# A change to a kernel

A Trainium2 kernel in raw Bass. Each change is traced through the code before it is run; then its result is given, and at the end why.

## The inputs

From the reference program:

~~~python
kernel_name = 'mk_vit_tower_d1_tok_img1024_r4_d2c3ae'
~~~

The reference program's inputs, by name, type and shape:

~~~text
x: float32 [16, 3, 96, 96]
L0_tok_W1: float32 [768, 256]
L0_tok_b1: float32 [256]
L0_tok_W2: float32 [256, 256]
L0_tok_b2: float32 [256]
L0_attn_w_norm_in: float32 [256]
L0_attn_w_norm_out: float32 [256]
L0_attn_router_w1: float32 [256, 128]
L0_attn_router_w2: float32 [128, 3]
L0_attn_router_b2: float32 [3]
L0_attn_ttt_w1: float32 [256, 64]
L0_attn_ttt_b1: float32 [64]
L0_attn_ttt_w2: float32 [64, 32]
L0_attn_ttt_b2: float32 [32]
L0_attn_lambdas: float32 [8]
L0_attn_slr_wq1: float32 [256, 32]
L0_attn_slr_wq2: float32 [256, 32]
L0_attn_slr_wk1: float32 [256, 32]
L0_attn_slr_wk2: float32 [256, 32]
L0_attn_slr_wv: float32 [256, 32]
L0_attn_slr_wo: float32 [32, 256]
L0_attn_slr_lam: float32 []
L0_attn_landmarks: float32 [64, 256]
L0_attn_mix_w: float32 [512, 256]
L0_attn_bus_compress: float32 [256, 128]
L0_attn_bus_expand: float32 [128, 256]
L0_attn_bus_publish: float32 [128, 128]
L0_ffn_W_fc: float32 [1024, 256]
L0_ffn_W_proj: float32 [256, 1024]
~~~

## The kernel

This version passes the check below. Parts that the changes do not touch are left out, as marked.

~~~python
from contextlib import ExitStack
import numpy as np
import concourse.bass as bass
from concourse import mybir
ALU = mybir.AluOpType
ACT = mybir.ActivationFunctionType
F32 = mybir.dt.float32
F32R = mybir.dt.float32r
AX = mybir.AxisListType
P = 128
D = 256
DF = D // P
B = 16
GRID = 6
S = GRID * GRID
T = B * S
PATCH = 16
KP = 3 * PATCH * PATCH // P
DH = 32
SLOTS = 64
BUS = 128
F = 1024
MF = F // P
PAIR = 2 * S
NPAIR = B // 2
HALF = 64
HEADS = 8
# ... lines 28 to 33 stand in the diff
G_TOKENS = tuple(n * S for n in G_IMAGES)
G_AT = (0, G_TOKENS[0])
NG = len(G_IMAGES)
NB = max(G_IMAGES)
NT = sum(G_TILES)
GT = max(G_TOKENS)
TILES = [(g, G_AT[g] + j * (G_TOKENS[g] // G_TILES[g]), G_TOKENS[g] // G_TILES[g])
         for g in range(NG) for j in range(G_TILES[g])]
TILES_OF = [[t for t, tile in enumerate(TILES) if tile[0] == g] for g in range(NG)]
# ... lines 43 to 45 left out
WC = 512
# ... lines 47 to 80 left out
def build(nc, v_d, pw0_d, pw1_d, a_d, b_d, c_d, f_d, p_d, out_d):
    thresholds = spike_thresholds()
    ctx = ExitStack()
    with ctx:
        def sb(name, shape, dtype=F32):
            return ctx.enter_context(nc.sbuf_tensor(name, shape, dtype))
# ... lines 87 to 95 left out
        def patches_of(x, k, g):
            at = k * W0 + D if g == 0 else KP * W0 + k * G_TOKENS[1]
# ... lines 98 to 104 left out
        wf = pw[:, 0:DF * F]
        wp = pw[:, DF * F:DF * F + MF * D]
        wf_hi, wf_lo = sb("wf_hi", [P, DF * F], F32R), sb("wf_lo", [P, DF * F], F32R)
        wp_hi, wp_lo = sb("wp_hi", [P, MF * D], F32R), sb("wp_lo", [P, MF * D], F32R)
# ... lines 109 to 118 left out
        mix = wc[:, 0:BUS_AT].rearrange("p (k n) -> p k n", k=2 * DF)
        compress_t = wc[:, BUS_AT:BUS_AT + D]
        publish_t = wc[:, BUS_AT + D:BUS_AT + D + BUS]
# ... lines 122 to 128 stand in the diff
        var_scale = sb("var_scale", [P, 2])
        var_shift = sb("var_shift", [P, 2])
        lam_scan = sb("lam_scan", [P, DF, GT])
# ... lines 132 to 139 left out
        ve = sb("ve", [P, NT, 2])
        rs = sb("rs", [P, NT, 2])
        nm = sb("nm", [P, NT, 2])
        xhat = sb("xhat", [P, NT, D])
        xT = sb("xT", [P, DF, T])
        a = sb("a", [P, NT, D])
# ... lines 146 to 152 stand in the diff
        vs = sb("vs", [PAIR, NPAIR, DH])
        route = sb("route", [P, DF, B])
        rhid, rexp, rden, rrec = (sb(n, [P, B]) for n in ("rhid", "rexp", "rden", "rrec"))
# ... lines 156 to 173 left out
        arc_m = sb("arc_m", [NB, NG])
        arc_b = sb("arc_b", [NB, NG])
        arc_e = sb("arc_e", [NB, NG, SLOTS])
        arc_s = sb("arc_s", [NB, NG])
        arc_r = sb("arc_r", [NB, NG])
# ... lines 179 to 202 stand in the diff
        XT_BANKS = [6, 0, 4, 0, 0]
        H_BANKS = [4, 5, 4, 2, 3]
        def ps_h(t):
            return bank[H_BANKS[t]][:, 0:D]
        def ps_xt(t, f):
            if t in TILES_OF[0]:
# ... lines 209 to 214 left out
        ps_bus = bank[1][:, :].rearrange("p (f n) -> p f n", f=DF)
# ... lines 216 to 224 left out
        def ps_arc(g):
            return bank[4][0:G_IMAGES[g], 0:SLOTS]
        def ps_arct(g):
            return bank[4][0:SLOTS, SLOTS:SLOTS + G_IMAGES[g]]
        PT = [[(0, PAIRS_OF[0][0:3]), (1, PAIRS_OF[0][3:])], [(1, PAIRS_OF[1])]]
        def ps_pt(b, n):
# ... lines 231 to 252 stand in the diff
            t, _, cols, b_ = Y_PARTS[i]
            return bank[b_][0:TILES[t][2], 0:cols]
        names = """v_in warm_ready out2_ready row_ready row_taken a_in b_in c_in f_in p_in const_zero
        const_ready pad_ready lam_ready mixs_ready rw2b_ready w1lo_ready pwhi_ready pwlo_ready
        wfhi_ready wflo_ready wphi_ready wplo_ready z_ready hidden_ready h_ready h0_ready
        stats_ready mv_ready ve_ready rs_ready nm_ready xhat_ready a_ready xt_ready xt_act xt_dve
        lw_ready pe_ready bus_ready lw_taken pe_taken bus_taken qk_ready q_taken k_taken v_ready
        v_taken route_ready r_ready rexp_ready rden_ready rrec_ready rhid_ready lg_ready lg_added
        lg_max lg_shift lg_exp lg_sum lg_gsum lg_rec gate_ready pfull_ready s_ready smax_ready
        sh_ready se_ready ssum_ready srec_ready sfac_ready neg_ready sp_ready probs_ready pt_ready
        pt_taken c_ready c_taken arc_ready arcm_ready arcb_ready arce_ready arcr_ready arcp_ready
# ... lines 264 to 270 stand in the diff
        K1 = KP // 2
        G1 = KP * W0
# ... lines 273 to 276 left out
        def _(sp_):
# ... lines 278 to 288 left out
            sp_.dma_start(wf[:, :], f_d).then_inc(s["f_in"], 16)
            sp_.dma_start(wp[:, :], p_d).then_inc(s["p_in"], 16)
            for i, (t, c0, cols, _) in enumerate(Y_PARTS):
                _, t0, n = TILES[t]
                sp_.wait_ge(s["result_ready"], i + 1)
                sp_.dma_start(out_d[t0:t0 + n, c0:c0 + cols], result[0:n, t, c0:c0 + cols]).then_inc(s["out_sem"], 16)
            sp_.wait_ge(s["out_sem"], 16 * len(Y_PARTS))
        @block.gpsimd
        def _(pool):
            g_ = nc.gpsimd
            g_.memset(warm[:, :], 0.5).then_inc(s["warm_ready"], 1)
            g_.memset(loaded[:, :], 0.0).then_inc(s["warm_ready"], 1)
            for k in range(KP):
                pool.wait_ge(s["pwhi_ready"], k + 1)
                g_.tensor_tensor(pw_lo[:, k * W0:k * W0 + D], pw[:, k * W0:k * W0 + D],
# ... lines 304 to 310 stand in the diff
            g_.memset(var_shift[:, 0:1], EPS_LN).then_inc(s["const_ready"], 1)
            g_.memset(var_shift[:, 1:2], EPS_RMS * EPS_LN).then_inc(s["const_ready"], 1)
            pool.wait_ge(s["const_zero"], 3)
            g_.affine_select(out=ident[:, :], in_=ident[:, :], compare_op=ALU.not_equal, fill=1.0,
                             base=0, pattern=[[-1, P]], channel_multiplier=1).then_inc(s["const_ready"], 1)
            for g in range(NG):
                t_, n_ = TILES_OF[g][0], TILES[TILES_OF[g][0]][2]
                part = image_sum[:, t_:t_ + G_TILES[g], :]
# ... lines 319 to 325 stand in the diff
                t_, n_ = TILES_OF[g][0], TILES[TILES_OF[g][0]][2]
                part = image_sum[:, t_:t_ + G_TILES[g], :]
# ... lines 328 to 334 stand in the diff
                g_.tensor_copy(lam_scan[:, f, :], lam[:, f:f + 1].to_broadcast([P, GT])).then_inc(s["lam_ready"], 1)
            def ln_power(t):
                n = TILES[t][2]
                pool.wait_ge(s["ve_ready"], t + 1)
                g_.tensor_tensor(rs[0:n, t, :], ve[0:n, t, :], minus_half[0:n, :], ALU.pow).then_inc(s["rs_ready"], 1)
            def rms_power(t):
                n = TILES[t][2]
                pool.wait_ge(s["rve_ready"], t + 1)
                g_.tensor_tensor(rr[0:n, t:t + 1], rve[0:n, t:t + 1], minus_half[0:n, 0:1],
                                 ALU.pow).then_inc(s["rr_ready"], 1)
            def add_residual(t):
                n = TILES[t][2]
                pool.wait_ge(s["out2_ready"], t + 1)
# ... lines 348 to 354 stand in the diff
                pool.wait_ge(hi_ready, c + 1)
                at = slice(c * WC, (c + 1) * WC)
                g_.tensor_tensor(lo[:, at], w[:, at], hi[:, at].bitcast(F32), ALU.subtract).then_inc(lo_ready, 1)
            def wf_low(c):
                low_part(wf, wf_hi, wf_lo, c, s["wfhi_ready"], s["wflo_ready"])
            def wp_low(c):
                low_part(wp, wp_hi, wp_lo, c, s["wphi_ready"], s["wplo_ready"])
            def hid_low(i):
                g, m = divmod(i, MF)
                pool.wait_ge(s["square_ready"], i + 1)
                pool.wait_ge(s["hidhi_ready"], i + 1)
                g_.tensor_tensor(hid_lo[:, m, group_span(g)], square[:, i % NBUF, 0:G_TOKENS[g]],
                                 hid_hi[:, m, group_span(g)].bitcast(F32),
                                 ALU.subtract).then_inc(s["hidlo_pool"], 1)
# ... lines 369 to 374 left out
            g_.tensor_scalar(one_minus_lam[:, :], lam, -1.0, 1.0, ALU.mult, ALU.add).then_inc(s["lam_ready"], 1)
            g_.memset(probs[:, :, :], 0.0).then_inc(s["pad_ready"], 1)
            g_.memset(comb[0:SLOTS, :], 0.0).then_inc(s["pad_ready"], 1)
            for g in range(NG):
                at = Q_AT[g] + G_TOKENS[g]
                g_.memset(qs[:, at:at + HALF - S], 0.0).then_inc(s["pad_ready"], 1)
            pool.wait_ge(s["b_in"], 16)
            for j in range(3):
                g_.tensor_copy(rw2_b[:, j, :], rw2[:, j:j + 1].to_broadcast([P, P])).then_inc(s["rw2b_ready"], 1)
            pool.wait_ge(s["c_in"], 16)
            pool.wait_ge(s["lam_ready"], 2 * DF + 1)
            for f in range(DF):
                g_.tensor_scalar(mix_ssm[:, f, :], mix[:, f, :], one_minus_lam[:, f:f + 1], None,
                                 ALU.mult).then_inc(s["mixs_ready"], 1)
# ... lines 389 to 392 left out
            for t in TILES_OF[0]:
                rms_power(t)
            for t in TILES_OF[0]:
                add_residual(t)
            wf_low(2)
# ... lines 398 to 406 stand in the diff
            rms_power(3)
            rms_power(4)
            hid_low(1)
            hid_low(3)
            hid_low(4)
# ... lines 412 to 421 left out
        def _(act):
# ... lines 423 to 426 left out
            for k in range(KP):
                act.wait_ge(pw0_in[k], 16)
                e.activation(pw_hi[:, k * W0:(k + 1) * W0], pw[:, k * W0:(k + 1) * W0],
                             ACT.Copy).then_inc(s["pwhi_ready"], 1)
            def patches_high(h):
                n1 = K1 * G_TOKENS[1]
                at = slice(G1 + h * n1, G1 + (h + 1) * n1)
                act.wait_ge(pw1_in[h], 16)
                e.activation(pw_hi[:, at], pw[:, at], ACT.Copy).then_inc(s["pwhi_ready"], 1)
            def silu(g):
                for m in range(DF):
                    act.wait_ge(s["z_ready"], g * DF + m + 1)
                    e.activation(hidden[:, m, group_span(g)], ps_z(g, m), ACT.Silu,
                                 bias=b1[:, m:m + 1]).then_inc(s["hidden_ready"], 1)
            def normed(t):
                n = TILES[t][2]
                act.wait_ge(s["nm_ready"], t + 1)
                e.activation(xhat[0:n, t, :], h0[0:n, t, :], ACT.Identity, bias=nm[0:n, t, 1:2],
                             scale=rs[0:n, t, 1:2]).then_inc(s["xhat_ready"], 1)
            def layernorm(t):
                n = TILES[t][2]
                e.activation(a[0:n, t, :], h0[0:n, t, :], ACT.Identity, bias=nm[0:n, t, 0:1],
                             scale=rs[0:n, t, 0:1]).then_inc(s["a_ready"], 1)
            def take_xt(t):
                _, t0, n = TILES[t]
                act.wait_ge(s["xt_ready"], t + 1)
                for f in range(1 if t in TILES_OF[0] else DF):
                    last = e.activation(xT[:, f, t0:t0 + n], ps_xt(t, f)[:, 0:n], ACT.Copy,
                                        scale=w_in[:, f:f + 1])
                last.then_inc(s["xt_act"], 1)
            def take_q(g):
                act.wait_ge(s["qk_ready"], g + 1)
                e.activation(qs[:, Q_AT[g]:Q_AT[g] + G_TOKENS[g]], ps_qk[g][0:2 * DH, :], ACT.Copy,
                             scale=float(DH) ** -0.5).then_inc(s["q_taken"], 1)
            def take_v(g):
                act.wait_ge(s["v_ready"], g + 1)
                j0, n = PAIRS_OF[g][0], len(PAIRS_OF[g])
                e.activation(vs[:, j0:j0 + n, :].rearrange("p j d -> p (j d)"), ps_v[g],
                             ACT.Copy).then_inc(s["v_taken"], 1)
# ... lines 466 to 475 left out
            def exp_arc(g):
                nb = G_IMAGES[g]
                act.wait_ge(s["arcb_ready"], g + 1)
                e.activation(arc_e[0:nb, g, :], ps_arc(g), ACT.Exp, bias=arc_b[0:nb, g:g + 1],
                             scale=float(D) ** -0.5, accum_out=arc_s[0:nb, g:g + 1]).then_inc(s["arce_ready"], 1)
            def take_probs(n_, g, part):
                act.wait_ge(s["pt_ready"], n_ + 1)
                b_, js = PT[g][part]
                e.activation(probs_t[:, js[0]:js[0] + len(js), :].rearrange("k j (i q) -> k j i q", i=2),
                             ps_pt(b_, len(js)).rearrange("k j (i q) -> k j i q", i=2)[:, :, :, 0:S],
                             ACT.Copy).then_inc(s["pt_taken"], 1)
            def squares(t):
                n = TILES[t][2]
                act.wait_ge(s["o_ready"], [1, 1, 2, 3, 3][t])
                if t >= 1:
                    act.wait_ge(s["ssq_ready"], t)
# ... lines 492 to 504 stand in the diff
                e.activation(f_hi[:, :, t0:t0 + n], ps_yt(t)[:, :, 0:n], ACT.Copy).then_inc(s["fhi_ready"], 1)
            def high_part(w, hi, c, ready):
                at = slice(c * WC, (c + 1) * WC)
                e.activation(hi[:, at], w[:, at], ACT.Copy).then_inc(ready, 1)
            def relu_of(i):
# ... lines 510 to 513 left out
                e.activation(relu[:, i % NBUF, 0:G_TOKENS[g]], ps_f(i), ACT.Relu).then_inc(s["relu_ready"], 1)
            def hid_high(i):
                g, m = divmod(i, MF)
                act.wait_ge(s["relu_ready"], i + 1)
                e.activation(hid_hi[:, m, group_span(g)], relu[:, i % NBUF, 0:G_TOKENS[g]],
                             ACT.Square).then_inc(s["hidhi_ready"], 1)
            act.wait_ge(s["v_in"], 16)
# ... lines 521 to 526 stand in the diff
                take_xt(t)
            silu(1)
            act.wait_ge(s["lw_ready"], 1)
            act.wait_ge(s["xt_dve"], 1)
            e.activation(lmwo_mix[:, :], ps_lw, ACT.Copy).then_inc(s["lw_taken"], 1)
            act.wait_ge(s["pe_ready"], 1)
            e.activation(pub_exp[:, :], ps_pe, ACT.Copy).then_inc(s["pe_taken"], 1)
# ... lines 534 to 553 left out
            squares(0)
            squares(1)
# ... lines 556 to 588 stand in the diff
            for i in range(MF, NG * MF):
                relu_of(i)
                hid_high(i)
        @block.tensor
        def _(pe):
            mm = nc.tensor.matmul
# ... lines 595 to 598 left out
            def keep_warm(b_, n):
                for _ in range(n):
                    mm(bank[b_][:, :], warm[:, 0:P], warm[:, :], start=True, stop=True)
# ... lines 602 to 640 left out
            def queries_keys(g):
                pe.wait_ge(s["xt_act"], TILES_OF[g][-1] + 1)
                pe.wait_ge(s["xt_dve"], G_TILES[0])
                if g >= 1:
                    pe.wait_ge(s["pt_taken"], 1)
                for k in range(DF):
                    last = mm(ps_qk[g], wqk[:, k, :], xT[:, k, group_span(g)],
                              start=(k == 0), stop=(k == DF - 1))
# ... lines 649 to 655 stand in the diff
                                  wv[:, k, :], start=(k == 0), stop=(k == DF - 1))
                last.then_inc(s["v_ready"], 1)
            def scores(g):
                pe.wait_ge(s["q_taken"], g + 1)
                pe.wait_ge(s["k_taken"], g + 1)
# ... lines 661 to 664 left out
                for i in range(2):
                    for b in range(G_FIRST[g], G_FIRST[g] + G_IMAGES[g]):
                        row = HALF * (b % 2)
# ... lines 668 to 690 left out
            def arc_transpose(g):
                nb = G_IMAGES[g]
                pe.wait_ge(s["arcp_ready"], g + 1)
                nc.tensor.transpose(ps_arct(g), arc_p[0:nb, g, :], ident[0:nb, 0:nb]).then_inc(s["arct_ready"], 1)
            def transpose_probs(g):
                pe.wait_ge(s["probs_ready"], 2 * (g + 1))
                pe.wait_ge(s["v_taken"], g + 1)
                for b_, js in PT[g]:
                    for jj, j in enumerate(js):
                        last = nc.tensor.transpose(ps_pt(b_, len(js))[:, jj, :], probs[:, j, :], ident[:, :])
                    last.then_inc(s["pt_ready"], 1)
# ... lines 702 to 710 left out
            def mixer(g, part, tiles=None):
                if part == 1:
                    pe.wait_ge(s["mixs_ready"], DF)
                    pe.wait_ge(s["ssm_ready"], DF * (g + 1))
                for t in tiles or TILES_OF[g]:
                    _, t0, n = TILES[t]
                    for k in range(DF):
                        left, right = (xT, mix[:, DF + k, :]) if part == 0 else (ssm, mix_ssm[:, k, :])
                        mm(ps_o(t)[0:n, :], left[:, k, t0:t0 + n], right,
                           start=(part == 0 and k == 0 and O_AT[t][1] == 0), stop=False,
                           skip_group_check=True)
# ... lines 722 to 730 left out
            def image_means(g, tiles=None):
                for t in tiles or TILES_OF[g]:
                    pe.wait_ge(s["out2_ready"], t + 1)
                    for f in range(DF):
                        n = TILES[t][2]
                        last = mm(ps_m(g, f), out2[0:n, t, f * P:(f + 1) * P],
                                  image_sum[0:n, t, G_FIRST[g]:G_FIRST[g] + G_IMAGES[g]],
                                  start=(t == TILES_OF[g][0] and f == 0), stop=(t == TILES_OF[g][-1]),
                                  skip_group_check=True)
                if t == TILES_OF[g][-1]:
# ... lines 741 to 763 stand in the diff
                transposes(lambda f: ps_yt(t)[:, f, :], yhat[:, t, :], n).then_inc(s["yt_ready"], 1)
            def mlp_up(i):
                g, m = divmod(i, MF)
                if m == 0:
                    pe.wait_ge(s["fhi_ready"], TILES_OF[g][-1] + 1)
                    pe.wait_ge(s["flo_ready"], TILES_OF[g][-1] + 1)
                if i >= len(FC_BANKS):
                    pe.wait_ge(s["relu_ready"], i - len(FC_BANKS) + 1)
                for k in range(DF):
                    at = slice(k * F + m * P, k * F + (m + 1) * P)
                    last = mm_split(ps_f(i), (wf_hi[:, at], wf_lo[:, at]),
                                    (f_hi[:, k, group_span(g)], f_lo[:, k, group_span(g)]),
                                    start=(k == 0), stop=(k == DF - 1))
                last.then_inc(s["fc_ready"], 1)
# ... lines 778 to 786 stand in the diff
                for m in ms:
                    if t == TILES_OF[g][0]:
                        j = MF * g + m
                        if j % 3 == 2:
                            pe.wait_ge(s["hidlo_dve"], (j + 1) // 3)
                        else:
                            pe.wait_ge(s["hidlo_pool"], by_pool(j + 1))
                    if m * D % WC == 0 and t == 0:
                        pe.wait_ge(s["wplo_ready"], m * D // WC + 1)
                    at = slice(m * D + c0, m * D + c0 + cols)
                    last = mm_split(ps_y(i), (hid_hi[:, m, t0:t0 + n], hid_lo[:, m, t0:t0 + n]),
                                    (wp_hi[:, at], wp_lo[:, at]), start=(m == 0), stop=(m == MF - 1))
                if ms[-1] == MF - 1:
                    last.then_inc(s["y_ready"], 1)
# ... lines 801 to 832 left out
            pe.wait_ge(s["h0_ready"], NT)
# ... lines 834 to 838 left out
            pe.wait_ge(s["xt_act"], NT)
# ... lines 840 to 850 left out
            for f in range(DF):
                last = mm(ps_bus[:, f, :], compress_t[:, f * P:(f + 1) * P], pub_exp[:, :],
                          start=True, stop=True)
# ... lines 854 to 891 stand in the diff
            transpose_y(4)
            mlp_down(2, range(3, MF))
            for i in range(MF, 2 * MF):
                mlp_up(i)
            mlp_down(3)
            mlp_down(4)
        @block.vector
        def _(dve):
            v = nc.vector
            for k in range(KP):
                dve.wait_ge(s["pwhi_ready"], k + 1)
                at = slice(k * W0 + D, (k + 1) * W0)
                v.tensor_tensor(pw_lo[:, at], pw[:, at], pw_hi[:, at].bitcast(F32),
                                ALU.subtract).then_inc(s["pwlo_ready"], 1)
            n1 = K1 * G_TOKENS[1]
            for h in range(2):
                dve.wait_ge(s["pwhi_ready"], KP + h + 1)
                at = slice(G1 + h * n1, G1 + (h + 1) * n1)
                v.tensor_tensor(pw_lo[:, at], pw[:, at], pw_hi[:, at].bitcast(F32),
                                ALU.subtract).then_inc(s["pwlo_ready"], 1)
# ... lines 912 to 940 left out
                v.tensor_copy(ks[:, group_span(g)], ps_qk[g][2 * DH:4 * DH, :]).then_inc(s["k_taken"], 1)
# ... lines 942 to 970 left out
            def make_probs(g):
                j0, n = PAIRS_OF[g][0], len(PAIRS_OF[g])
                v.tensor_tensor(sp[:, 0, j0:j0 + n, :], se[:, 0, j0:j0 + n, :],
                                srec[:, 0, j0:j0 + n].unsqueeze(2).to_broadcast([P, n, S]),
                                ALU.mult).then_inc(s["sp_ready"], 1)
                dve.wait_ge(s["sfac_ready"], g + 1)
                v.tensor_tensor(sp[:, 1, j0:j0 + n, :], se[:, 1, j0:j0 + n, :],
                                sfac[:, j0:j0 + n].unsqueeze(2).to_broadcast([P, n, S]),
                                ALU.mult).then_inc(s["sp_ready"], 1)
                dve.wait_ge(s["sp_ready"], 2 * (g + 1))
                for r in range(2):
                    rows = slice(r * HALF, (r + 1) * HALF)
                    v.tensor_tensor(probs[rows, j0:j0 + n, r * S:(r + 1) * S], sp[rows, 0, j0:j0 + n, :],
                                    sp[rows, 1, j0:j0 + n, :], ALU.add).then_inc(s["probs_ready"], 1)
# ... lines 985 to 993 left out
            def router_shift(g):
                js, nb = images_of(g), G_IMAGES[g]
# ... lines 996 to 1014 left out
            def arc_shift(g):
                nb = G_IMAGES[g]
# ... lines 1017 to 1021 left out
            def arc_probs(g):
                nb = G_IMAGES[g]
# ... lines 1024 to 1028 left out
            def gated_arc(g):
                dve.wait_ge(s["arct_ready"], g + 1)
                dve.wait_ge(s["pfull_ready"], g + 1)
                v.tensor_tensor(comb[0:SLOTS, G_AT[g] + S - 1:G_AT[g] + G_TOKENS[g]:S], ps_arct(g),
                                p_full[0:SLOTS, images_of(g)], ALU.mult).then_inc(s["arc_taken"], 1)
            def gated_context(g):
                b0, nb = G_FIRST[g], G_IMAGES[g]
                dve.wait_ge(s["gate_ready"], g + 1)
                dve.wait_ge(s["c_ready"], g + 1)
                v.tensor_tensor(comb[SLOTS:SLOTS + DH, group_span(g)].rearrange("p (b s) -> p b s", s=S),
                                ps_c(g).rearrange("p (b s) -> p b s", s=S),
                                gate[SLOTS:SLOTS + DH, b0:b0 + nb].unsqueeze(2).to_broadcast([DH, nb, S]),
                                ALU.mult).then_inc(s["c_taken"], 1)
            def rms_arg(t):
                n = TILES[t][2]
                dve.wait_ge(s["ssq_ready"], t + 1)
                v.tensor_scalar(rve[0:n, t:t + 1], ssq[0:n, t:t + 1], EPS_RMS, None,
                                ALU.add).then_inc(s["rve_ready"], 1)
            def mixer_out(t):
                n = TILES[t][2]
                dve.wait_ge(s["rr_ready"], t + 1)
                v.scalar_tensor_tensor(rms[0:n, t, :], ps_o(t)[0:n, :], rr[0:n, t:t + 1], w_out[0:n, :],
                                       ALU.mult, ALU.mult).then_inc(s["rms_ready"], 1)
            def mixer_add(t):
                n = TILES[t][2]
                dve.wait_ge(s["rms_ready"], t + 1)
                dve.wait_ge(s["a_ready"], t + 1)
# ... lines 1056 to 1065 stand in the diff
                dve.wait_ge(s["h1p_ready"], t + 1)
                v.tensor_tensor(h1[0:n, t, :], ps_x(t)[0:n, :], h1p[0:n, t, :], ALU.add).then_inc(s["h1_ready"], 1)
            def h1_stats(t):
                n = TILES[t][2]
                dve.wait_ge(s["h1_ready"], t + 1)
# ... lines 1071 to 1085 stand in the diff
                _, t0, n = TILES[t]
                dve.wait_ge(s["fhi_ready"], t + 1)
                v.tensor_tensor(f_lo[:, :, t0:t0 + n], ps_yt(t)[:, :, 0:n], f_hi[:, :, t0:t0 + n].bitcast(F32),
                                ALU.subtract).then_inc(s["flo_ready"], 1)
            def square_of(i):
                g = i // MF
                dve.wait_ge(s["relu_ready"], i + 1)
                if i >= NBUF and (i - NBUF) % 3 != 2:
                    dve.wait_ge(s["hidlo_pool"], by_pool(i - NBUF + 1))
                elif i >= NBUF:
                    dve.wait_ge(s["hidlo_dve"], (i - NBUF + 1) // 3)
                v.tensor_tensor(square[:, i % NBUF, 0:G_TOKENS[g]], relu[:, i % NBUF, 0:G_TOKENS[g]],
                                relu[:, i % NBUF, 0:G_TOKENS[g]], ALU.mult).then_inc(s["square_ready"], 1)
            def hid_low(i):
                g, m = divmod(i, MF)
                dve.wait_ge(s["square_ready"], i + 1)
                dve.wait_ge(s["hidhi_ready"], i + 1)
                v.tensor_tensor(hid_lo[:, m, group_span(g)], square[:, i % NBUF, 0:G_TOKENS[g]],
                                hid_hi[:, m, group_span(g)].bitcast(F32),
                                ALU.subtract).then_inc(s["hidlo_dve"], 1)
            def spike_step(i, j):
# ... lines 1107 to 1119 stand in the diff
                    v.scalar_tensor_tensor(result_, count_, 1.0 / NUM_STEPS, h1_,
                                           ALU.mult, ALU.add).then_inc(s["result_ready"], 1)
            def spikes(i, first=0, end=NUM_STEPS + 1):
                for j in range(first, end):
                    spike_step(i, j)
            def last_spikes(i):
# ... lines 1126 to 1128 left out
                for j in range(NUM_STEPS + 1):
                    for h in range(2):
                        at = slice(c0 + h * half, c0 + (h + 1) * half)
                        y_ = ps_y(i)[:, h * half:(h + 1) * half]
                        count_ = count[0:n, t, at]
                        if j == 0:
                            dve.wait_ge(s["y_ready"], i + 1)
                            v.tensor_scalar(count_, y_, thresholds[0], None,
                                            ALU.is_gt).then_inc(s["count_ready"], 1)
                        elif j < NUM_STEPS:
                            dve.wait_ge(s["count_ready"], done + 2 * (j - 1) + h + 1)
                            v.scalar_tensor_tensor(count_, y_, thresholds[j], count_,
                                                   ALU.is_gt, ALU.add).then_inc(s["count_ready"], 1)
# ... lines 1142 to 1184 left out
            dve.wait_ge(s["pad_ready"], 2 + NG)
# ... lines 1186 to 1189 left out
            dve.wait_ge(s["xt_act"], NT)
# ... lines 1191 to 1204 left out
            take_k(1)
            mixer_out(2)
# ... lines 1207 to 1253 stand in the diff
            h1_stats(3)
            h1_moments(3)
            h1_stats(4)
            h1_var(3)
            h1_moments(4)
# ... lines 1259 to 1317 left out
~~~

## The check

Each version is built for the chip and then run in the instruction-level simulator with its race detector on. The run must end, and the outputs must be finite and agree with the reference within bounds. A version can fail by a data race, a semaphore race, a deadlock, NaN or inf, wrong values, a read of memory that it has not written, or a refusal by the build. The simulator fills memory that was never written with NaN and refuses most reads of bytes that still belong to an earlier tile. The race detector takes semaphore waits and drains, with what follows from them, as order. Queue order serves between TensorE's matmuls and transposes, except in the row-tile case below; on another engine it does not order a compute instruction's write after an earlier compute instruction's read, whatever the distance. It also counts as data races, when nothing orders them, two engines on one PSUM bank and 32-partition quadrant, reads included; two matmuls from different row tiles of one tiling mode into one bank and quadrant; and two Pool instructions in which different Q7 cores both read or both write the same 16 partitions, the cores being counted from each operand's start partition. A wait on an engine's compute instruction covers its earlier compute instructions. Most reads of SBUF or PSUM bytes last written under another tensor's name are refused, padding included.

## Change 1, to the kernel above

~~~diff
--- before.py
+++ after.py
@@ -28,6 +28,7 @@
 EPS_LN = 1e-5
 EPS_RMS = 1.1920929e-07
 BETA, THRESHOLD, NUM_STEPS = 0.9, 1.0, 5
+QUAD = 32
 G_IMAGES = (10, 6)
 G_TILES = (3, 2)
 G_FIRST = (0, G_IMAGES[0])
@@ -122,7 +123,7 @@
         expand = wc[:, BUS_AT + D + BUS:PACK_C]
         ident = sb("ident", [P, P])
         image_sum = sb("image_sum", [P, NT, B])
-        image_row = sb("image_row", [NB, GT])
+        image_row = sb("image_row", [P, GT], F32R)
         minus_half = sb("minus_half", [P, 2])
         warm = sb("warm", [P, 512], mybir.dt.bfloat16)
         loaded = sb("loaded", [P, 2])
@@ -146,7 +147,7 @@
         out2 = sb("out2", [P, NT, D])
         lmwo_mix = sb("lmwo_mix", [SLOTS + DH, D])
         pub_exp = sb("pub_exp", [BUS, D])
-        bus_w = sb("bus_w", [P, DF, D])
+        bus_hi, bus_lo = sb("bus_hi", [P, DF, D], F32R), sb("bus_lo", [P, DF, D], F32R)
         Q_AT = [G_AT[g] + g * (HALF - S) for g in range(NG)]
         qs = sb("qs", [2 * DH, T + NG * (HALF - S)])
         ks = sb("ks", [2 * DH, T])
@@ -179,24 +180,31 @@
         arc_p = sb("arc_p", [NB, NG, SLOTS])
         comb = sb("comb", [SLOTS + DH, T])
         ssm = sb("ssm", [P, DF, T])
-        sqj = sb("sqj", [P, D])
+        sqj = sb("sqj", [P, D], mybir.dt.bfloat16)
         ssq = sb("ssq", [P, NT])
         rve = sb("rve", [P, NT])
         rr = sb("rr", [P, NT])
         rms = sb("rms", [P, NT, D])
         h1p = sb("h1p", [P, NT, D])
-        mean = sb("mean", [P, NG, DF, NB])
-        row = sb("row", [NB, NG, D])
+        mean = sb("mean", [P, DF, P], F32R)
+        row = sb("row", [P, D], F32R)
         h1 = h1p
         stats2 = sb("stats2", [P, NT, 6])
         mv2 = sb("mv2", [P, NT, 2])
         ve2 = sb("ve2", [P, NT])
         rs2 = sb("rs2", [P, NT])
+        hsum = sb("hsum", [P, NT])
+        nmean = sb("nmean", [P, NT])
+        var2 = sb("var2", [P, NT])
+        theta = sb("theta", [P, NUM_STEPS])
+        theta_eps = sb("theta_eps", [P, NUM_STEPS])
+        thr = sb("thr", [P, G_TILES[0], NUM_STEPS])
         yhat = rms
         f_hi, f_lo = sb("f_hi", [P, DF, T], F32R), sb("f_lo", [P, DF, T], F32R)
         relu = sb("relu", [P, NBUF, GT])
         square = sb("square", [P, NBUF, GT])
         count, result = xhat, a
+        image_row_f = relu[0:QUAD, 0, :]
         bank = [ctx.enter_context(nc.psum_tensor(f"bank{i}", [P, 512], F32)) for i in range(8)]
         def ps_z(g, m):
             return bank[2 * g + m][:, 0:G_TOKENS[g]]
@@ -231,22 +239,25 @@
             return bank[b][0:PAIR, 0:n * P].rearrange("p (j q) -> p j q", j=n)
         def ps_c(g):
             return bank[(7, 5)[g]][SLOTS:SLOTS + DH, 0:G_TOKENS[g]]
-        O_AT = [(2, 0), (2, D), (3, 0), (6, 0), (6, D)]
-        Y_PARTS = [(0, 0, D, 4), (1, 0, D, 5), (2, 0, D, 6), (3, 0, D, 7), (4, 0, D, 4)]
-        X_BANKS = [2, 0, 3, 6, 7]
-        YT_BANKS = [7, 4, 5, 1, 0]
-        FC_BANKS = [0, 2, 3]
+        O_AT = [(2, 0), (2, D), (3, 0), (0, 0), (0, D)]
+        Y_PARTS = [(0, 0, D, 4), (1, 0, D, 5), (2, 0, D, 0), (3, 0, D, 7), (4, 0, D, 4)]
+        X_BANKS = [2, 6, 3, 0, 7]
+        YT_AT = [(7, 0), (4, 0), (5, 0), (1, 0), (1, D)]
+        FC_BANKS = [6, 2, 3]
+        BUS_BANKS = [5, 1]
+        M_AT = 64
         def ps_o(t):
             b_, at = O_AT[t]
             return bank[b_][:, at:at + D]
         def ps_x(t):
             return bank[X_BANKS[t]][:, 0:D]
         def ps_m(g, f):
-            return bank[5][:, f * NB:f * NB + G_IMAGES[g]]
+            return bank[BUS_BANKS[g]][:, M_AT + f * NB:M_AT + f * NB + G_IMAGES[g]]
         def ps_row(g):
-            return bank[5][0:G_IMAGES[g], D:2 * D]
+            return bank[BUS_BANKS[g]][:, D:2 * D]
         def ps_yt(t):
-            return bank[YT_BANKS[t]][:, 0:D].rearrange("p (f n) -> p f n", f=DF)
+            b_, at = YT_AT[t]
+            return bank[b_][:, at:at + D].rearrange("p (f n) -> p f n", f=DF)
         def ps_f(i):
             return bank[FC_BANKS[i % len(FC_BANKS)]][:, 0:G_TOKENS[i // MF]]
         def ps_y(i):
@@ -264,7 +275,8 @@
         arct_ready arc_taken ssm_ready o_ready ssq_ready rve_ready rr_ready rms_ready h1p_ready
         m_ready mean_ready x_ready h1_ready stats2_ready mv2_ready ve2_ready rs2_ready yhat_ready
         yt_ready fhi_ready flo_ready fc_ready relu_ready square_ready hidhi_ready hidlo_pool
-        hidlo_dve y_ready count_ready result_ready out_sem""".split()
+        hidlo_dve y_ready count_ready result_ready out_sem row_base rowlo_ready buslo_ready meanhi_ready
+        nmean_ready var2_ready thr_ready theta_ready""".split()
         s = {n: sem(n) for n in names}
         pw0_in = [sem(f"pw0_in{k}") for k in range(KP)]
         pw1_in = [sem(f"pw1_in{h}") for h in range(2)]
@@ -304,7 +316,11 @@
                                  pw_hi[:, k * W0:k * W0 + D].bitcast(F32), ALU.subtract).then_inc(s["w1lo_ready"], 1)
             g_.memset(ident[:, :], 0.0).then_inc(s["const_zero"], 1)
             g_.memset(image_sum[:, :, :], 1.0).then_inc(s["const_zero"], 1)
-            g_.memset(image_row[:, :], 1.0).then_inc(s["const_zero"], 1)
+            g_.memset(image_row_f, 1.0).then_inc(s["const_zero"], 1)
+            g_.memset(mean[:, :, :].bitcast(F32), 0.0).then_inc(s["theta_ready"], 1)
+            for j in range(NUM_STEPS):
+                g_.memset(theta[:, j:j + 1], thresholds[j]).then_inc(s["theta_ready"], 1)
+                g_.memset(theta_eps[:, j:j + 1], thresholds[j] * EPS_LN).then_inc(s["theta_ready"], 1)
             g_.memset(minus_half[:, :], -0.5).then_inc(s["const_ready"], 1)
             g_.memset(var_scale[:, 0:1], 1.0).then_inc(s["const_ready"], 1)
             g_.memset(var_scale[:, 1:2], 1.0 + EPS_RMS).then_inc(s["const_ready"], 1)
@@ -319,7 +335,7 @@
                 g_.affine_select(out=part, in_=part, compare_op=ALU.is_ge, fill=0.0, base=G_AT[g],
                                  pattern=[[n_, G_TILES[g]], [-S, B]],
                                  channel_multiplier=1).then_inc(s["const_zero"], 1)
-            g_.affine_select(out=image_row[:, :], in_=image_row[:, :], compare_op=ALU.is_ge, fill=0.0,
+            g_.affine_select(out=image_row_f, in_=image_row_f, compare_op=ALU.is_ge, fill=0.0,
                              base=0, pattern=[[1, GT]], channel_multiplier=-S).then_inc(s["const_zero"], 1)
             pool.wait_ge(s["const_zero"], 6)
             for g in range(NG):
@@ -328,7 +344,7 @@
                 g_.affine_select(out=part, in_=part, compare_op=ALU.is_ge, fill=0.0, base=S - 1 - G_AT[g],
                                  pattern=[[-n_, G_TILES[g]], [S, B]],
                                  channel_multiplier=-1).then_inc(s["const_ready"], 1)
-            g_.affine_select(out=image_row[:, :], in_=image_row[:, :], compare_op=ALU.is_ge, fill=0.0,
+            g_.affine_select(out=image_row_f, in_=image_row_f, compare_op=ALU.is_ge, fill=0.0,
                              base=S - 1, pattern=[[-1, GT]], channel_multiplier=S).then_inc(s["const_ready"], 1)
             pool.wait_ge(s["v_in"], 16)
             for f in range(DF):
@@ -348,7 +364,7 @@
                 g_.tensor_tensor(h1p[0:n, t, :], out2[0:n, t, :], h0[0:n, t, :], ALU.add).then_inc(s["h1p_ready"], 1)
             def ln2_power(t):
                 n = TILES[t][2]
-                pool.wait_ge(s["ve2_ready"], t + 1)
+                pool.wait_ge(s["ve2_ready"], t - G_TILES[0] + 1)
                 g_.tensor_tensor(rs2[0:n, t:t + 1], ve2[0:n, t:t + 1], minus_half[0:n, 0:1],
                                  ALU.pow).then_inc(s["rs2_ready"], 1)
             def low_part(w, hi, lo, c, hi_ready, lo_ready):
@@ -398,9 +414,6 @@
             wf_low(3)
             wp_low(0)
             wp_low(1)
-            ln2_power(0)
-            ln2_power(1)
-            ln2_power(2)
             wp_low(2)
             wp_low(3)
             hid_low(0)
@@ -492,13 +505,21 @@
                 e.activation(sqj[0:n, :], ps_o(t)[0:n, :], ACT.Square, scale=float(D) ** -0.5,
                              accum_out=ssq[0:n, t:t + 1]).then_inc(s["ssq_ready"], 1)
             def take_row(g):
-                nb = G_IMAGES[g]
                 act.wait_ge(s["row_ready"], g + 1)
-                e.activation(row[0:nb, g, :], ps_row(g), ACT.Copy).then_inc(s["row_taken"], 1)
-            def take_h1(t):
-                n = TILES[t][2]
-                act.wait_ge(s["x_ready"], t + 1)
-                e.activation(h1[0:n, t, :], ps_x(t)[0:n, :], ACT.Copy).then_inc(s["h1_ready"], 1)
+                e.activation(row[0:HALF, :], ps_row(g)[0:HALF, :], ACT.Copy).then_inc(s["row_taken"], 1)
+            def center(t):
+                n = TILES[t][2]
+                act.wait_ge(s["nmean_ready"], t + 1)
+                e.activation(yhat[0:n, t, :], h1[0:n, t, :], ACT.Identity,
+                             bias=nmean[0:n, t:t + 1]).then_inc(s["yhat_ready"], 1)
+            def variance(t):
+                n = TILES[t][2]
+                act.wait_ge(s["yhat_ready"], t + 1)
+                act.wait_ge(s["ssq_ready"], NT)
+                if t >= 1:
+                    act.wait_ge(s["var2_ready"], t)
+                e.activation(sqj[0:n, :], yhat[0:n, t, :], ACT.Square, scale=float(D) ** -0.5,
+                             accum_out=var2[0:n, t:t + 1]).then_inc(s["var2_ready"], 1)
             def f_high(t):
                 _, t0, n = TILES[t]
                 act.wait_ge(s["yt_ready"], t + 1)
@@ -521,6 +542,9 @@
             patches_high(0)
             silu(0)
             patches_high(1)
+            act.wait_ge(s["const_ready"], 9)
+            for q in range(P // QUAD):
+                e.activation(image_row[q * QUAD:(q + 1) * QUAD, :], image_row_f, ACT.Copy).then_inc(s["row_base"], 1)
             for t in TILES_OF[0]:
                 normed(t)
             for t in TILES_OF[0]:
@@ -556,33 +580,37 @@
             squares(2)
             take_q(1)
             act.wait_ge(s["bus_ready"], 1)
-            e.activation(bus_w[:, :, :], ps_bus, ACT.Copy).then_inc(s["bus_taken"], 1)
+            e.activation(bus_hi[:, :, :], ps_bus, ACT.Copy).then_inc(s["bus_taken"], 1)
+            high_part(wf, wf_hi, 2, s["wfhi_ready"])
+            high_part(wf, wf_hi, 3, s["wfhi_ready"])
             exp_router(1)
             exp_arc(1)
-            high_part(wf, wf_hi, 2, s["wfhi_ready"])
             exps(1)
-            high_part(wf, wf_hi, 3, s["wfhi_ready"])
             act.wait_ge(s["p_in"], 16)
             high_part(wp, wp_hi, 0, s["wphi_ready"])
+            high_part(wp, wp_hi, 1, s["wphi_ready"])
             take_row(0)
-            high_part(wp, wp_hi, 1, s["wphi_ready"])
+            take_v(1)
+            high_part(wp, wp_hi, 2, s["wphi_ready"])
             layernorm(3)
-            high_part(wp, wp_hi, 2, s["wphi_ready"])
-            for t in TILES_OF[0]:
-                take_h1(t)
-            take_v(1)
+            center(0)
+            center(1)
+            f_high(0)
+            center(2)
+            f_high(1)
+            f_high(2)
             high_part(wp, wp_hi, 3, s["wphi_ready"])
             layernorm(4)
-            f_high(0)
-            f_high(1)
-            f_high(2)
-            take_probs(2, 1, 0)
             for i in range(MF):
                 relu_of(i)
                 hid_high(i)
-                if i == 1:
+                if i == 0:
+                    take_probs(2, 1, 0)
+                if i == 3:
                     squares(3)
                     squares(4)
+            for t in TILES_OF[0]:
+                variance(t)
             take_row(1)
             f_high(3)
             f_high(4)
@@ -649,7 +677,7 @@
                 last.then_inc(s["qk_ready"], 1)
             def values(g):
                 if g >= 1:
-                    pe.wait_ge(s["bus_taken"], 1)
+                    pe.wait_ge(s["buslo_ready"], 1)
                 for jj, j in enumerate(PAIRS_OF[g]):
                     for k in range(DF):
                         last = mm(ps_v[g][:, jj * DH:(jj + 1) * DH], xT[:, k, j * PAIR:(j + 1) * PAIR],
@@ -741,23 +769,20 @@
                     last.then_inc(s["m_ready"], 1)
             def bus_rows(g):
                 pe.wait_ge(s["mean_ready"], g + 1)
-                pe.wait_ge(s["bus_taken"], 1)
+                pe.wait_ge(s["buslo_ready"], 1)
                 for k in range(DF):
-                    last = mm(ps_row(g), mean[:, g, k, 0:G_IMAGES[g]], bus_w[:, k, :],
-                              start=(k == 0), stop=(k == DF - 1))
+                    mm(ps_row(g), mean[:, k, :], bus_lo[:, k, :], start=(k == 0), stop=False)
+                    last = mm(ps_row(g), mean[:, k, :], bus_hi[:, k, :], start=False, stop=(k == DF - 1))
                 last.then_inc(s["row_ready"], 1)
-            def residual(t):
-                n = TILES[t][2]
-                pe.wait_ge(s["h1p_ready"], max(t + 1, 2))
-                mm(ps_x(t)[0:n, :], ident[0:n, 0:n], h1p[0:n, t, :], start=True, stop=False)
             def bus_spread(g):
-                nb = G_IMAGES[g]
+                pe.wait_ge(s["row_base"], P // QUAD)
                 pe.wait_ge(s["row_taken"], g + 1)
+                pe.wait_ge(s["rowlo_ready"], g + 1)
                 for t in TILES_OF[g]:
                     _, t0, n = TILES[t]
                     at = t0 - G_AT[g]
-                    mm(ps_x(t)[0:n, :], image_row[0:nb, at:at + n], row[0:nb, g, :],
-                       start=(g > 0), stop=True).then_inc(s["x_ready"], 1)
+                    mm(ps_x(t)[0:n, :], image_row[:, at:at + n], row[:, :],
+                       start=True, stop=True).then_inc(s["x_ready"], 1)
             def transpose_y(t):
                 n = TILES[t][2]
                 pe.wait_ge(s["yhat_ready"], t + 1)
@@ -778,9 +803,7 @@
             def mlp_down(i, ms=range(MF)):
                 t, c0, cols, _ = Y_PARTS[i]
                 g, t0, n = TILES[t]
-                if ms[0] == 0 and i == 1:
-                    pe.wait_ge(s["row_taken"], 2)
-                elif ms[0] == 0 and i == 2:
+                if ms[0] == 0 and i == 2:
                     pe.wait_ge(s["h1_ready"], 4)
                 elif ms[0] == 0 and i >= 4:
                     pe.wait_ge(s["result_ready"], i - 3)
@@ -854,38 +877,35 @@
             last.then_inc(s["bus_ready"], 1)
             arc_logits(1)
             scores(1)
-            keep_warm(0, 4)
+            mixer(1, 0)
             pe.wait_ge(s["lg_added"], NG)
             image_means(0)
-            residual(0)
+            values(1)
             bus_rows(0)
-            arc_transpose(1)
-            pe.wait_ge(s["q_taken"], 2)
-            pe.wait_ge(s["k_taken"], 2)
-            residual(1)
-            residual(2)
+            mixer(1, 1, [3])
             pe.wait_ge(s["sh_ready"], 2)
             bus_spread(0)
-            values(1)
-            mixer(1, 0)
+            arc_transpose(1)
+            mixer(1, 1, [4])
             pe.wait_ge(s["arc_taken"], NG)
             for t in TILES_OF[0]:
                 transpose_y(t)
-            transpose_probs(1)
-            mixer(1, 1)
             pe.wait_ge(s["wflo_ready"], DF * F // WC)
             for i in range(MF):
                 mlp_up(i)
                 if i == 0:
+                    transpose_probs(1)
+                if i == 1:
                     context(1)
-                if i == 1:
+                if i == 2:
                     mixer_end(1)
-                if i == 6:
-                    image_means(1)
+            mlp_down(0, range(4))
+            image_means(1)
+            mlp_down(0, range(4, MF))
             bus_rows(1)
-            mlp_down(0)
+            mlp_down(1, range(3))
             bus_spread(1)
-            mlp_down(1)
+            mlp_down(1, range(3, MF))
             mlp_down(2, range(2))
             transpose_y(3)
             mlp_down(2, range(2, 3))
@@ -1056,10 +1076,36 @@
                 v.tensor_tensor(out2[0:n, t, :], rms[0:n, t, :], a[0:n, t, :], ALU.add).then_inc(s["out2_ready"], 1)
             def take_mean(g):
                 nb = G_IMAGES[g]
+                sums = bank[BUS_BANKS[g]][:, M_AT:M_AT + DF * NB].rearrange("p (f b) -> p f b", f=DF)[:, :, 0:nb]
                 dve.wait_ge(s["m_ready"], g + 1)
-                v.tensor_scalar(mean[:, g, :, 0:nb],
-                                bank[5][:, 0:DF * NB].rearrange("p (f b) -> p f b", f=DF)[:, :, 0:nb],
-                                1.0 / S, 0.1, ALU.mult, ALU.mult).then_inc(s["mean_ready"], 1)
+                v.tensor_scalar(mean[:, :, 0:nb], sums, 0.1 / S, None, ALU.mult).then_inc(s["meanhi_ready"], 1)
+                dve.wait_ge(s["meanhi_ready"], g + 1)
+                v.scalar_tensor_tensor(mean[:, :, QUAD:QUAD + nb], sums, 0.1 / S, mean[:, :, 0:nb].bitcast(F32),
+                                       ALU.mult, ALU.subtract).then_inc(s["mean_ready"], 1)
+            def bus_low():
+                dve.wait_ge(s["bus_taken"], 1)
+                v.tensor_tensor(bus_lo[:, :, :], ps_bus, bus_hi[:, :, :].bitcast(F32),
+                                ALU.subtract).then_inc(s["buslo_ready"], 1)
+            def row_low(g):
+                dve.wait_ge(s["row_taken"], g + 1)
+                v.tensor_tensor(row[HALF:P, :], ps_row(g)[0:HALF, :], row[0:HALF, :].bitcast(F32),
+                                ALU.subtract).then_inc(s["rowlo_ready"], 1)
+            def h1_sum(t):
+                n = TILES[t][2]
+                dve.wait_ge(s["x_ready"], t + 1)
+                dve.wait_ge(s["h1p_ready"], t + 1)
+                v.scalar_tensor_tensor(h1[0:n, t, :], ps_x(t)[0:n, :], 1.0, h1p[0:n, t, :], ALU.mult, ALU.add,
+                                       accum_out=hsum[0:n, t:t + 1]).then_inc(s["h1_ready"], 1)
+            def h1_mean(t):
+                n = TILES[t][2]
+                dve.wait_ge(s["h1_ready"], t + 1)
+                v.tensor_scalar(nmean[0:n, t:t + 1], hsum[0:n, t:t + 1], -1.0 / D, None,
+                                ALU.mult).then_inc(s["nmean_ready"], 1)
+            def scaled_thresholds(t):
+                n = TILES[t][2]
+                dve.wait_ge(s["var2_ready"], t + 1)
+                v.scalar_tensor_tensor(thr[0:n, t, :], theta[0:n, :], var2[0:n, t:t + 1], theta_eps[0:n, :],
+                                       ALU.mult, ALU.add).then_inc(s["thr_ready"], 1)
             def h1_add(t):
                 n = TILES[t][2]
                 dve.wait_ge(s["x_ready"], t + 1)
@@ -1071,15 +1117,15 @@
                 v.bn_stats(stats2[0:n, t, :], h1[0:n, t, :]).then_inc(s["stats2_ready"], 1)
             def h1_moments(t):
                 n = TILES[t][2]
-                dve.wait_ge(s["stats2_ready"], t + 1)
+                dve.wait_ge(s["stats2_ready"], t - G_TILES[0] + 1)
                 v.bn_aggr(mv2[0:n, t, :], stats2[0:n, t, :]).then_inc(s["mv2_ready"], 1)
             def h1_var(t):
                 n = TILES[t][2]
-                dve.wait_ge(s["mv2_ready"], t + 1)
+                dve.wait_ge(s["mv2_ready"], t - G_TILES[0] + 1)
                 v.tensor_scalar(ve2[0:n, t:t + 1], mv2[0:n, t, 1:2], EPS_LN, None, ALU.add).then_inc(s["ve2_ready"], 1)
             def make_yhat(t):
                 n = TILES[t][2]
-                dve.wait_ge(s["rs2_ready"], t + 1)
+                dve.wait_ge(s["rs2_ready"], t - G_TILES[0] + 1)
                 v.tensor_scalar(yhat[0:n, t, :], h1[0:n, t, :], mv2[0:n, t, 0:1], rs2[0:n, t:t + 1],
                                 ALU.subtract, ALU.mult).then_inc(s["yhat_ready"], 1)
             def f_low(t):
@@ -1107,13 +1153,15 @@
                 t, c0, cols, _ = Y_PARTS[i]
                 n = TILES[t][2]
                 count_, h1_, result_ = (x[0:n, t, c0:c0 + cols] for x in (count, h1, result))
+                over = thr[0:n, t, j:j + 1] if t in TILES_OF[0] and j < NUM_STEPS else thresholds[min(j, NUM_STEPS - 1)]
                 if j == 0:
                     dve.wait_ge(s["y_ready"], i + 1)
-                    v.tensor_scalar(count_, ps_y(i), thresholds[0], None,
+                    dve.wait_ge(s["thr_ready"], min(t + 1, G_TILES[0]))
+                    v.tensor_scalar(count_, ps_y(i), over, None,
                                     ALU.is_gt).then_inc(s["count_ready"], 1)
                 elif j < NUM_STEPS:
                     dve.wait_ge(s["count_ready"], NUM_STEPS * i + j)
-                    v.scalar_tensor_tensor(count_, ps_y(i), thresholds[j], count_,
+                    v.scalar_tensor_tensor(count_, ps_y(i), over, count_,
                                            ALU.is_gt, ALU.add).then_inc(s["count_ready"], 1)
                 else:
                     dve.wait_ge(s["count_ready"], NUM_STEPS * (i + 1))
@@ -1207,47 +1255,47 @@
             mixer_add(1)
             router_shift(1)
             mixer_add(2)
+            bus_low()
             arc_shift(1)
             shift_scores(1)
             take_mean(0)
             router_gates(1)
             arc_probs(1)
+            row_low(0)
             probs_factors(1)
+            h1_sum(0)
+            h1_mean(0)
             gated_arc(1)
-            make_probs(1)
-            h1_stats(0)
-            h1_moments(0)
-            h1_stats(1)
-            h1_var(0)
-            h1_moments(1)
-            h1_stats(2)
-            h1_var(1)
-            h1_moments(2)
-            h1_var(2)
-            make_yhat(0)
-            make_yhat(1)
-            make_yhat(2)
+            h1_sum(1)
+            h1_mean(1)
+            h1_sum(2)
+            h1_mean(2)
             f_low(0)
             f_low(1)
             f_low(2)
+            make_probs(1)
+            square_of(0)
             gated_context(1)
-            square_of(0)
             square_of(1)
+            square_of(2)
+            hid_low(2)
+            square_of(3)
             rms_arg(3)
             rms_arg(4)
-            square_of(2)
-            hid_low(2)
+            square_of(4)
             mixer_out(3)
-            square_of(3)
             mixer_out(4)
+            square_of(5)
             mixer_add(3)
             mixer_add(4)
-            square_of(4)
-            square_of(5)
             hid_low(5)
-            take_mean(1)
             square_of(6)
             square_of(7)
+            take_mean(1)
+            scaled_thresholds(0)
+            scaled_thresholds(1)
+            scaled_thresholds(2)
+            row_low(1)
             spikes(0, 0, 2)
             h1_add(3)
             h1_add(4)
~~~

### Trace

1. Hunks in order.
 - Constants: `QUAD = 32`.
 - Buffers: `image_row` becomes [128, 360] F32R. `bus_w` splits into `bus_hi`/`bus_lo`. `sqj` becomes bf16. `mean` is [P, 2, 128] F32R and `row` is [P, 256] F32R. New small tensors are `hsum`, `nmean`, `var2`, `theta`, `theta_eps`, `thr`. `image_row_f` aliases `relu[0:32, 0, :]`.
 - PSUM map: O tiles 3 and 4 move to bank 0, Y part 2 to bank 0, X to `[2, 6, 3, 0, 7]`, YT tiles 3 and 4 both to bank 1 (columns 0 and 256), FC to `[6, 2, 3]`, and means/rows to banks 5 and 1.
 - Eight new semaphores.
 - Pool: memsets of the base, `mean` and thetas; group-0 `ln2_power` removed; waits rebased by 3.
 - ACT: `take_row` reworked; `center` and `variance` added; `image_row` copies added; order changed.
 - PE: split `bus_rows`, no `residual`, reordered, a wait dropped in `mlp_down`.
 - DVE: `take_mean` split; `bus_low`, `row_low`, `h1_sum`, `h1_mean`, `scaled_thresholds` added; order changed.

2. Selector base. `const_zero` reaches 3 after ident, `image_sum` and `image_row_f`, then 6 after two `affine_select`s plus one; both waits match. `const_ready` counts 1+2+2+1+2+1 = 9, which is ACT's wait. The four copies fill rows 0–31, 32–63, 64–95 and 96–127; rows 10–31 of each block are zero, since 36·10 = 360. Can `relu_of(0)` overwrite the base too soon? PE waits `row_base` 4 in `bus_spread(0)`, ahead of `mlp_up(0)`, whose result `relu_of(0)` reads. If that ACT wait is on `fc_ready` (lines left out), the base read is covered.

3. `mean` zeros and thetas. Nothing printed waits on `theta_ready`. DVE, however, runs `dve.wait_ge(s["pad_ready"], 2 + NG)`, met by later Pool memsets, and a wait covers earlier instructions of that engine. `take_mean(0)` and `scaled_thresholds` come later, so both are ordered.

4. Bus arithmetic. Columns 0..9 of `mean` hold the high part and 32..41 the low part, so `ps_row` rows 0..9 and 32..41 hold the two products. `row[0:64]` is the rounded copy and `row[64:128]` the remainder; `image_row` adds all four blocks. In group 1, columns 6..9 stay from group 0, but selector rows 6..9 are zero for columns below 216. The values are right. `row_low` has one PSUM input, one SBUF input and 64 partitions shifted to start 64, the same kind of shift `ks` uses in reverse.

5. Reuse of `mean` and `row`. `take_mean(1)` waits `m_ready` 2, incremented by a PE matmul behind `bus_rows(0)`. `take_row(1)` waits `row_ready` 2, behind `bus_spread(0)` on PE and, through `mean_ready` 2, behind DVE `row_low(0)`. Ordered.

6. Bank 0 for O tiles 3 and 4. `mixer(1, 0)` follows `scores(1)`, which waits `q_taken` 2 and `k_taken` 2; the old `keep_warm(0, 4)` wrote that bank at the same place. Tile 3 starts with a clear and tile 4 uses columns 256.. without one; both have 108 rows, so the quadrants agree.

7. `bus_spread(0)` into banks 2, 6 and 3. The readers of O 0–2 are over through `out2_ready` 3 in `image_means(0)`; the h1 residual is now added on DVE after `h1p_ready`. The lines placing scores are left out, but the `sh_ready` 2 wait stands before the spread. The dropped `residual` wait takes nothing needed with it.

8. Group 0's down path. YT 0, 1, 2 use banks 7, 4, 5. Bank 5's row readers are waited for by `row_taken` and `rowlo_ready`, and bank 4 by `arc_taken`. `mlp_up` waits `fhi_ready` 3 and `flo_ready` 3, which also covers `h1_sum` reading banks 2, 6, 3. `context(1)` in bank 5 is read by `gated_context(1)` before `mixer_end(1)` (its waits are left out).

9. Progress. ACT's `center(0)` needs DVE `h1_mean(0)`, fed by `bus_spread(0)`, fed by ACT `take_row(0)` and DVE `row_low(0)`, both earlier. DVE `gated_arc(1)` needs `arc_transpose(1)`, issued after the spread. `take_probs(2, 1, 0)` at i == 0 meets `transpose_probs(1)` behind `mlp_up(0)`. `rms_arg(3)` comes after `square_of(3)`; Pool's `hid_low(0)` precedes `rms_power(3)`, so NBUF of 3 or more gives no cycle. NBUF itself is left out. No cycle is shown.

10. Tail of group 1, bank 0 and 7. Y part 2 waits `h1_ready` 4, so `h1_add(3)` has read `ps_x(3)` in bank 0. Y part 3 in bank 7 follows `transpose_y(4)`, whose `yhat_ready` 5 follows `h1_add(4)`. Both close. `yhat_ready` is fed by ACT 1..3 and DVE 4..5, ordered through PE's spread.

11. Tail of group 1, bank 1. Before, YT 3 and 4 had banks 1 and 0. Now `YT_AT = [..., (1, 0), (1, D)]`. PE issues `transpose_y(3)`, `mlp_down(2, range(2, 3))`, `transpose_y(4)`. Is the second transpose held until the first is read? `transpose_y` has the one wait `pe.wait_ge(s["yhat_ready"], t + 1)`, i.e. 5 for t = 4. `mlp_down(2, range(2, 3))` has t = 2, which is not the first tile of its group, and `ms[0]` is 2, so no wait fires.
 The readers of tile 3 are `f_high(3)` on ACT, released by `yt_ready` 4, and `f_low(3)` on DVE, released by `fhi_ready` 4. Each reads bank 1 on all 128 partitions while `transpose_y(4)` writes bank 1, columns 256.., on all 128. Disjoint columns do not help: the Trainium skill's PSUM page says two engines in one bank and quadrant collide at any address.

12. Could `yhat_ready` 5 carry the order? Only if DVE's `f_low(3)` precedes `make_yhat(4)`. That tail is left out. The printed part interleaves the two tiles ahead of any normalising: `h1_stats(4)`, `h1_var(3)`, `h1_moments(4)`. `f_low(3)` must also wait for a PE transpose and an ACT copy after `make_yhat(3)`. The diff changes nothing in that tail, which was written when the banks differed and no such order was needed. No printed line supplies the order.

13. Weighing. The selector, split and group-0 chains close on named lines. The uncovered access is `transpose_y(4)` writing bank 1 against `f_high(3)`/`f_low(3)` reading it. Unless the unprinted DVE tail happens to order them, the race detector is expected to report a PSUM bank conflict, ahead of any value comparison.

Verdict before the run: it fails with a data race (chance of passing: 24 in 100).

### Result

The version failed with a data race.

~~~text
PsumBankConflict: PSUM bank conflict (core 0): PE WRITE(bank1) and the earlier Activation READ(bank1) both use PSUM bank 1, partitions 0-31, and nothing orders them: the earlier instruction is Activation instruction #95 and engine PE is only synchronized with Activation instructions through #94.
Prior Instruction I-415 : ACT Activation wait:S[yt_ready]>=4 out=[dt.float32r@f_hi_set+360:[[1152, 128], [576, 2], [1, 108]]] in=[dt.float32@bank1_set:[[512, 128], [128, 2], [1, 108]], 0, 1, 0] func=ActivationFunctionType.Copy  update:S[fhi_ready]++1
Current Instruction I-945 :  PE Matmult wait:S[yhat_ready]>=5 out=[dt.float32@bank1_set+256:[[512, 128], [1, 108]]] in=[dt.float32@ident_set:[[128, 108], [1, 108]], dt.float32@rms_set+1024:[[1280, 108], [1, 128]]] start_tensor_calc=True stop_tensor_calc=True is_transpose=True tile_size=(128, 128) tile_position=(0, 0) 
~~~

## Trying a fix

Steps 11 and 12 found this: `f_high(3)`, Activation #95 on `yt_ready` 4, reads bank 1 while `transpose_y(4)`, released by `yhat_ready` 5, writes `bank1_set+256`. The `(1, D)` in `YT_AT` set it off. Tile 4 needs a bank whose readers PE has already waited for.

~~~diff
--- before.py
+++ after.py
@@ -243,5 +243,5 @@
         Y_PARTS = [(0, 0, D, 4), (1, 0, D, 5), (2, 0, D, 0), (3, 0, D, 7), (4, 0, D, 4)]
         X_BANKS = [2, 6, 3, 0, 7]
-        YT_AT = [(7, 0), (4, 0), (5, 0), (1, 0), (1, D)]
+        YT_AT = [(7, 0), (4, 0), (5, 0), (1, 0), (6, 0)]
         FC_BANKS = [6, 2, 3]
         BUS_BANKS = [5, 1]
~~~

Bank 6 last holds `mlp_up(6)`. Its reader `relu_of(6)` is covered by the last `hidlo_pool` wait of `mlp_down(0, range(4, MF))`, since Pool's `hid_low(7)` waits `hidhi_ready` 8. The next writer, `mlp_up(9)`, follows the waits for `fhi_ready` 5 and `flo_ready` 5 in `mlp_up(8)`. No wait is added, so no new cycle arises. What remains is a later fault in the unprinted DVE tail or in the values, which lowers the chance moderately. Chance of passing: 85 in 100.

The patched version passed the check.

The run confirms that bank 6 closes the race; the patched version was not run on a chip. The patch cures the fault without a wait and gives up only the sharing of bank 1 by tiles 3 and 4. The forecast's cover of `relu_of(6)` leans on left-out lines: `by_pool` and where Pool runs `hid_low(7)`. Printed lines give the same cover: `bus_spread(1)` waits for `row_taken` 2, which ACT's `take_row(1)` raises after `relu_of(7)`, and PE issues it before `transpose_y(4)`. Another repair, not run, would keep bank 1 and make `transpose_y(4)` wait for `fhi_ready` 4 and `flo_ready` 4, if the left-out DVE tail allows it.

## Why change 1 failed

The deciding rule stands in the check and on the Trainium skill's PSUM page: two engines collide by bank and quadrant, not by column. Before the change `YT_BANKS = [7, 4, 5, 1, 0]` kept the two tiles in banks 1 and 0, so no such wait was needed.

A chip is exposed too: the page says the hardware does not arbitrate, raises `PSUM_COLLISION`, and corrupts colliding reads. Whether these two would overlap in time is not run.

The trace in hindsight. The verdict before the run was right, and step 11 decided it.

Step 12 rested on the left-out DVE tail, asking whether `f_low(3)` might precede `make_yhat(4)`. The message settles that: had `f_low(3)`'s `fhi_ready` wait for 4 come before the fifth `yhat_ready`, PE would have been synchronized through Activation #95, not #94.

Step 9 leaned on the unprinted NBUF, steps 2 and 8 on waits not printed, and step 7 on the unprinted placing of the scores. The patched version keeps all of those lines and passes, which settles these doubts for the check. The trace's other reader, `f_low(3)`, is not named in the message; the patch separates it by bank as well.

To carry over. When a change moves two PSUM tiles into one bank and a shared quadrant, even at disjoint columns, check that any two accesses to them by different engines are ordered by a wait, direct or through a chain; the writer's wait on its own input need not supply that order.
